# A change to a kernel

A Trainium2 kernel in raw Bass. Each change is traced through the code before it is run; then its result is given, and at the end why.

## The inputs

From the reference program:

~~~python
kernel_name = 'mk_flamingo_gated_d2_seqx_r4_841d1a'
~~~

The reference program's inputs, by name, type and shape:

~~~text
x: float32 [16, 256, 256]
ctx_1024: float32 [16, 77, 256]
g_xattn: float32 [2]
g_ffn: float32 [2]
L0_xattn_Wq: float32 [256, 256]
L0_xattn_bq: float32 [256]
L0_xattn_Wk: float32 [256, 16]
L0_xattn_bk: float32 [16]
L0_xattn_Wv: float32 [256, 16]
L0_xattn_bv: float32 [16]
L0_ffn_ln_gamma: float32 [256]
L0_ffn_ln_beta: float32 [256]
L0_ffn_mu: float32 [256, 16, 16]
L0_ffn_scale: float32 [1]
L0_ffn_w1: float32 [16, 256, 64]
L0_ffn_b1: float32 [16, 64]
L0_ffn_w2: float32 [16, 64, 256]
L0_ffn_b2: float32 [16, 256]
L1_xattn_w1: float32 [256, 1024]
L1_xattn_b1: float32 [1024]
L1_xattn_w2: float32 [1024, 256]
L1_xattn_b2: float32 [256]
L1_xattn_g1: float32 [256]
L1_xattn_beta1: float32 [256]
L1_xattn_g2: float32 [256]
L1_xattn_beta2: float32 [256]
L1_xattn_g3: float32 [256]
L1_xattn_beta3: float32 [256]
L1_ffn_gate_w: float32 [8, 256]
L1_ffn_W1: float32 [8, 384, 256]
L1_ffn_W2: float32 [8, 256, 192]
L1_ffn_Ws1: float32 [768, 256]
L1_ffn_Ws2: float32 [256, 384]
~~~

## The kernel

This version passes the check below. Parts that the changes do not touch are left out, as marked.

~~~python
from contextlib import ExitStack
import concourse.bass as bass
from concourse import mybir
F32 = mybir.dt.float32
F32R = mybir.dt.float32r
F16 = mybir.dt.float16
BF16 = mybir.dt.bfloat16
U32 = mybir.dt.uint32
ALU = mybir.AluOpType
ACT = mybir.ActivationFunctionType
AX = mybir.AxisListType
P = 128
NB, S, D = 16, 256, 256
TT = S // P
KD = D // P
# ... lines 16 to 19 left out
SLOTS = NE0 * NS0
# ... lines 21 to 27 left out
TB = 512
NBLK = NB * S // TB
BT = TB // P
NT = NB * S // P
TOKENS = NB * S
# ... lines 33 to 36 left out
FILL = ROWS // P // (NB - 1)
# ... lines 38 to 40 left out
    def __init__(self, sem, per=1, step=1):
        self.sem, self.per, self.step = sem, per, step
def need(eng, sig, b, count=None):
    count = sig.per if count is None else count
    eng.wait_ge(sig.sem, (b * sig.per + count) * sig.step)
def alone(eng):
    eng.nop(nofuse=True)
def reuse(eng, sig, b, count=None):
    if isinstance(b, int) and b == 0:
        return
    count = sig.per if count is None else count
    eng.wait_ge(sig.sem, (b * sig.per + (count - sig.per)) * sig.step)
# ... lines 53 to 59 left out
def reuse2(eng, sig, b, count=None):
# ... lines 61 to 64 left out
def run(eng, order, steps, n):
    behind = max(step[0] for step in order)
    def turn(first):
        for stage, name, *part in order:
            b = first - stage
            if name in steps and not (isinstance(b, int) and (b < 0 or b >= n)):
                steps[name](b, *part)
    for t in range(behind + 1):
        turn(t)
    with eng.Fori(behind, n - 1) as i:
        turn(i + 1)
    for t in range(n, n + behind):
        turn(t)
# ... lines 78 to 83 left out
class Kernel:
# ... lines 85 to 87 left out
    def sb(self, ctx, name, shape, dt=F32):
        return ctx.enter_context(self.nc.sbuf_tensor(name, shape, dt))
    def ps(self, ctx, name, shape, dt=F32):
        return ctx.enter_context(self.nc.psum_tensor(name, shape, dt))
    def sig(self, ctx, name, per=1, step=1):
        sem = ctx.enter_context(self.nc.semaphore(name))
        self.used.append(sem.num)
        return Signal(sem, per, step)
# ... lines 96 to 104 left out
    def build(self):
# ... lines 106 to 108 left out
        with ExitStack() as whole:
            self.X = self.sb(whole, "x_all", [P, NB, TT, D])
# ... lines 111 to 114 left out
            with ExitStack() as moe:
                self.CT = self.sb(moe, "combineT_all", [P, NB, TT, S])
                self.SL = self.sb(moe, "slots_all", [P, KD, NB, SLOTS])
                self.rcomb = self.sb(moe, "combine_scale_all", [P, NB, TT])
# ... lines 119 to 126 left out
                with ExitStack() as mlp:
# ... lines 128 to 132 left out
                    self.rows = self.sb(mlp, "f_rows", [P, 7, D])
# ... lines 134 to 145 left out
    def phase_a(self, c):
        nc, ins = self.nc, self.ins
        X, CT, SL, ident = self.X, self.CT, self.SL, self.ident
        sb = lambda n, s, d=F32: self.sb(c, n, s, d)
        sig = lambda n, per=1, step=1: self.sig(c, n, per, step)
# ... lines 151 to 163 left out
        mu = sb("mu", [P, KD, SLOTS])
        mu_sq = sb("mu_sq", [P, KD, SLOTS])
# ... lines 166 to 168 left out
        mu_unit = sb("mu_unit", [P, KD, SLOTS])
# ... lines 170 to 172 left out
        vall = sb("v_all", [L, NB, HD])
        vstat = sb("v_and_one", [L, 2 * HD])
        z = sb("z", [P, TT, D])
        zT = sb("zT", [P, KD, S])
        qT = sb("qT", [P, KD, S])
# ... lines 178 to 189 left out
        rs2 = sb("rs2", [P, TT])
        xg = sb("xg", [P, TT, D])
        xn = sb("xn", [P, TT, D])
# ... lines 193 to 199 stand in the diff
        erec = sb("erec", [P, 2, TT])
        comb = sb("comb", [P, TT, SLOTS])
        dispT = sb("dispT", [P, TT, S])
        disp = sb("disp", [P, TT, SLOTS])
# ... lines 204 to 208 left out
        psR = self.ps(c, "ps_turned", [P, 512])
        psL = self.ps(c, "ps_logits", [P, 2, 256])
        psM = self.ps(c, "ps_logitsT", [P, 2, 256])
# ... lines 212 to 217 left out
        mu_diag_done, mu_bc_mm, mu_done = sig("mu_diag_done"), sig("mu_bc_mm"), sig("mu_done")
        v_out, kv_mm, kb_done = sig("v_out"), sig("kv_mm"), sig("kb_done")
        st1, mv1_done, rs1_step, z_done = sig("st1"), sig("mv1_done"), sig("rs1_step", 2), sig("z_done")
        zt_mm, zt_ev, q_mm, q_ev = sig("zt_mm"), sig("zt_ev"), sig("q_mm"), sig("q_ev")
        sc_mm, mx_done, sub_done, exp_done = sig("sc_mm", 4), sig("mx_done", 4), sig("sub_done", 4), sig("exp_done", 4)
        pt_mm, pt_ev = sig("pt_mm", 4), sig("pt_ev", 4)
# ... lines 224 to 230 stand in the diff
        ct_mm, ct_ev, dt_mm, dt_ev, sl_mm, sl_ev = sig("ct_mm"), sig("ct_ev"), sig("dt_mm"), sig("dt_ev"), sig("sl_mm"), sig("sl_ev")
        expert_loads = [(self.w1, ins["w1_pairs"].rearrange("(k p) (q h) -> p k q h", p=P, h=P)),
                        (self.w2, ins["L0_ffn_w2"].rearrange("(q j) h d -> (j h) q d", j=2)),
# ... lines 234 to 254 stand in the diff
                sp.dma_start(at(X, b), ins["x"].rearrange("b (t p) d -> p b t d", p=P)[:, b] if isinstance(b, int)
                             else at(ins["x"].rearrange("b (t p) d -> p b t d", p=P), b)).then_inc(x_in.sem, 16)
            def load_ctx(b):
# ... lines 258 to 265 left out
            with sp.Fori(1, NB) as b:
# ... lines 267 to 273 left out
            sp.wait_ge(rows_cleared.sem, 16 * (NB - 1))
        def probT_part(eng, copy, b, u):
# ... lines 276 to 280 left out
            copy(dst, psT[0:L].rearrange("k g q -> k q g")).then_inc(pt_ev.sem, 1)
        @block.gpsimd
        def _(pool):
# ... lines 284 to 307 left out
            def rstd1(b):
# ... lines 309 to 313 left out
            def v_load(b):
# ... lines 315 to 318 left out
            def rstd2(b):
                need(pool, mv2_done, b)
                alone(pool)
                pool.tensor_scalar(rs2[:], mv2[:, :, 1], 1.0 + LN_EPS, LN_EPS * LN_EPS, ALU.mult, ALU.add)\
                    .then_inc(rs2_step.sem, 1)
                need(pool, rs2_step, b, 1)
# ... lines 325 to 331 stand in the diff
                pool.tensor_tensor(ru[:], ru[:], self.minus_half[:, 0:TT], ALU.pow).then_inc(ru_step.sem, 1)
            run(pool, order, dict(rstd1=rstd1, v_load=v_load, rstd2=rstd2, runit=runit), NB)
        @block.scalar
        def _(act):
            nc.scalar.dma_start(X[:, 0], ins["x"].rearrange("b (t p) d -> p b t d", p=P)[:, 0]).then_inc(x_in.sem, 16)
            nc.scalar.dma_start(spread_rows[:], ins["row_consts"]).then_inc(row_in.sem, 16)
            nc.scalar.dma_start(self.gates[:], ins["gate_rows"]).then_inc(gate_in.sem, 16)
            act.wait_ge(gate_in.sem, 16)
            act.activation(self.gates[:], self.gates[:], ACT.Tanh).then_inc(gate_done.sem, 1)
            act.wait_ge(filled.sem, 1)
            act.wait_ge(const_in.sem, 16)
            def zT_out(b):
                need(act, zt_mm, b)
                reuse(act, q_mm, b)
                act.copy(zT[:].rearrange("p k s -> p (k s)"), psA[:]).then_inc(zt_ev.sem, 1)
            def q_out(b):
                need(act, q_mm, b)
                reuse(act, sc_mm, b)
                for k in range(KD):
                    ins_ = act.activation(qT[:, k, :], psA[:, k * S:(k + 1) * S], ACT.Identity, bias=bq[:, k:k + 1])
                ins_.then_inc(q_ev.sem, 1)
            def kv_move(b):
                need(act, kv_mm, b)
                reuse(act, kb_done, b)
                act.copy(kT[:], psA[:, 0:L])
                act.copy(at2(vall, b), psA[0:L, P:P + HD]).then_inc(v_out.sem, 1)
            def values_out(b, w):
                need(act, pv_mm, b, w + 1)
                reuse(act, back_mm, b)
# ... lines 361 to 372 stand in the diff
                for t in range(TT):
                    ins_ = act.mul(dispT[:, t, :], dispT[:, t, :], erec[:, 1, t:t + 1])
                ins_.then_inc(dn_done.sem, 1)
            def exps(b, u):
                need(act, sub_done, b, u + 1)
                act.activation(prob[:, u % 2], prob[:, u % 2], ACT.Exp, scale=float(D) ** -0.5,
                               bias=exp_bias[:, 0:1]).then_inc(exp_done.sem, 1)
            def squares(b):
                need(act, xn_done, b)
                reuse(act, ss_done, b)
                reuse(act, ru_step, b, 1)
                for t in range(TT):
                    ins_ = act.activation(sq[:, t, :], xn[:, t, :], ACT.Square, accum_out=ss[:, t:t + 1])
# ... lines 386 to 399 stand in the diff
                need(act, nm_done, b, 2)
                reuse(act, dt_mm, b)
                reuse(act, rec_done, b, 2)
                for t in range(TT):
                    ins_ = act.activation(dispT[:, t, :], psM[:, t, :], ACT.Exp, bias=negmax[:, 1, t:t + 1],
                                          accum_out=esum[:, 1, t:t + 1])
                ins_.then_inc(de_done.sem, 1)
            def combineT_out(b):
                need(act, ct_mm, b)
                act.copy(at(CT, b), psR[:].rearrange("p (k s) -> p k s", k=TT)).then_inc(ct_ev.sem, 1)
            def disp_out(b):
                need(act, dt_mm, b)
                reuse(act, sl_mm, b)
                act.copy(disp[:].rearrange("p k s -> p (k s)"), psR[:]).then_inc(dt_ev.sem, 1)
            def slots_out(b):
                need(act, sl_mm, b)
                for k in range(KD):
# ... lines 417 to 423 stand in the diff
        @block.vector
        def _(dve):
            dve.wait_ge(mu_in.sem, 16)
# ... lines 427 to 435 left out
            dve.wait_ge(mu_bc_mm.sem, 1)
            dve.wait_ge(row_in.sem, 16)
            dve.wait_ge(const_in.sem, 16)
            dve.scalar_tensor_tensor(out=mu_unit[:], in0=mu[:], scalar=scale0[:, 0:1],
                                     in1=spread(psB[:, 0:SLOTS].rearrange("p (a s) -> p a s", a=1), 1, KD), op0=ALU.mult, op1=ALU.mult)\
               .then_inc(mu_done.sem, 1)
            def kv_out(b):
                need(dve, v_out, b)
                reuse(dve, sc_mm, b)
                dve.scalar_tensor_tensor(out=kblock[:], in0=spread(kT[:].rearrange("p (a l) -> p a l", a=1), 1, UG // 2),
                                         scalar=bk[:, 0:1], in1=spread(hmask[:].rearrange("p (g a) -> p g a", a=1), 2, L),
# ... lines 447 to 459 left out
            def ln1_stats(b):
                need(dve, x_in, b)
                stats(b, at(X, b), bs1, st1, z_done)
            def ln1_mean(b):
                aggregate(b, bs1, mv1, st1, mv1_done)
            def ln1_apply(b):
                need(dve, rs1_step, b)
                reuse(dve, zt_mm, b)
                x = at(X, b)
                for t in range(TT):
                    last = dve.tensor_scalar(z[:, t, :], x[:, t, :], mv1[:, t, 0:1], rs1[:, t:t + 1], ALU.subtract, ALU.mult)
                last.then_inc(z_done.sem, 1)
            score_groups = psS[:, :, 0:UG // 2 * L].rearrange("p c (g l) -> p c g l", l=L)
            def row_max(b, u):
                need(dve, sc_mm, b, u + 1)
                dve.tensor_reduce(mx[:].rearrange("p (c g) -> p c g", c=2), score_groups, AX.X, ALU.max)\
                   .then_inc(mx_done.sem, 1)
            def scores_out(b, u):
# ... lines 478 to 482 left out
                dve.tensor_tensor(prob[:, u % 2].rearrange("p (c g) l -> p c g l", c=2), score_groups,
                                  spread(mx[:].rearrange("p (c g a) -> p c g a", c=2, a=1), 3, L),
                                  ALU.subtract).then_inc(sub_done.sem, 1)
            def probT_out(b, u):
# ... lines 487 to 489 left out
            def out_rec(b, tile):
                need(dve, back_mm, b, tile + 1)
                dve.reciprocal(orec[:, tile, :], per_head(tile)[:, :, HD]).then_inc(o_step.sem, 1)
            def out_scale(b, tile):
# ... lines 494 to 497 left out
            def x1(b):
                need(dve, o_step, b)
                dve.tensor_tensor(at(X, b), at(X, b), oprod[:].rearrange("p t g d -> p t (g d)"), ALU.add).then_inc(x1_done.sem, 1)
            def ln2_stats(b):
                need(dve, x1_done, b)
                stats(b, at(X, b), bs2, st2, xn_done)
            def ln2_mean(b):
                aggregate(b, bs2, mv2, st2, mv2_done)
            def ln2_center(b):
                x = at(X, b)
                need(dve, mv2_done, b)
                for t in range(TT):
                    last = dve.scalar_tensor_tensor(out=xg[:, t, :], in0=x[:, t, :], scalar=mv2[:, t, 0:1], in1=gam0,
                                                    op0=ALU.subtract, op1=ALU.mult)
                last.then_inc(xg_done.sem, 1)
            def ln2_scale(b):
                need(dve, rs2_step, b)
                need(dve, xg_done, b)
                reuse(dve, sl_mm, b)
                reuse(dve, ss_done, b)
                for t in range(TT):
                    last = dve.scalar_tensor_tensor(out=xn[:, t, :], in0=xg[:, t, :], scalar=rs2[:, t:t + 1], in1=bet0,
# ... lines 520 to 528 stand in the diff
                dve.tensor_reduce(negmax[:, 1, :], psM[:], AX.X, ALU.max, negate=True).then_inc(nm_done.sem, 1)
            def normalise(b):
                need(dve, ce_done, b)
# ... lines 532 to 534 left out
            def comb_scale(b):
                need(dve, rec_done, b)
                dve.tensor_scalar(at2(self.rcomb, b), erec[:, 0, :], self.gates[:, 2:3], None, ALU.mult)
            run(dve, order, dict(kv_out=kv_out, ln1_stats=ln1_stats, ln1_apply=ln1_apply, row_max=row_max, scores_out=scores_out,
                                 probT_out=probT_out, x1=x1, out_rec=out_rec, out_scale=out_scale, ln1_mean=ln1_mean, ln2_mean=ln2_mean,
                                 neg_maxT=neg_maxT, comb_scale=comb_scale, ln2_stats=ln2_stats, ln2_center=ln2_center, ln2_scale=ln2_scale,
                                 neg_max=neg_max, normalise=normalise), NB)
        @block.tensor
        def _(pe):
            def mm(out, lhsT, rhs, start=True, stop=True):
                return pe.matmul(out, lhsT, rhs, start=start, stop=stop)
            pe.wait_ge(filled.sem, 1)
            pe.wait_ge(mu_sq_done.sem, 1)
            for h in range(KD):
                for k in range(KD):
                    last = mm(psA[:, h * 256:h * 256 + P], mu_sq[:, k, h * P:(h + 1) * P], ones[:], k == 0, k == KD - 1)
            last.then_inc(mu_ss_mm.sem, 1)
            pe.wait_ge(mu_diag_done.sem, 1)
            for h in range(KD):
                last = mm(psB[:, h * P:(h + 1) * P], ones[:], mu_diag[:, h, :])
            last.then_inc(mu_bc_mm.sem, 1)
            pe.wait_ge(mu_done.sem, 1)
            pe.wait_ge(const_in.sem, 16)
            def turn4(dst, src):
                for k in range(2):
                    for t in range(2):
                        last = pe.transpose(dst[:, k * S + t * P:k * S + (t + 1) * P], src[:, t, k * P:(k + 1) * P], ident[:])
                return last
            def kv(b):
                need(pe, ctx_in, b)
                reuse2(pe, o_step, b)
                for k in range(KD):
                    mm(psA[:, 0:L], wk[:, k, :], ctxT[:, k, 0:L], k == 0, k == KD - 1)
                for k in range(KD):
                    last = mm(psA[0:L, P:P + HD], ctxT[:, k, 0:L], wv[:, k, 0:HD], k == 0, k == KD - 1)
                last.then_inc(kv_mm.sem, 1)
            def turn_z(b):
                need(pe, z_done, b)
                need(pe, v_out, b)
                turn4(psA, z).then_inc(zt_mm.sem, 1)
            def queries(b):
                need(pe, zt_ev, b)
                for m in range(KD):
                    for k in range(KD):
                        last = mm(psA[:, m * S:(m + 1) * S], wq[:, k, m * P:(m + 1) * P], zT[:, k, :], k == 0, k == KD - 1)
                last.then_inc(q_mm.sem, 1)
            def scores(b, u):
# ... lines 582 to 588 left out
                for h in range(2):
                    rows = slice(h * P // 2, (h + 1) * P // 2)
                    last = mm(psS[:, h, 0:UG // 2 * L], qT[rows, chunk, tile * P:(tile + 1) * P],
                              kblock[rows].rearrange("p g l -> p (g l)"))
                last.then_inc(sc_mm.sem, 1)
            def turn_p(b, u):
# ... lines 595 to 603 left out
            def values(b, w):
# ... lines 605 to 608 left out
                for j in range(4):
                    last = mm((psA[:], psB)[w][j * 2 * HD:(j + 1) * 2 * HD, :], vstat[:], heads[:, w, j])
                last.then_inc(pv_mm.sem, 1)
            def turn_values(b, tile):
                need(pe, vt_ev, b)
                for w in range(2):
                    for i in range(2):
                        n = 2 * w + i
                        last = pe.transpose((psA[:], psB)[tile][:, n * P:(n + 1) * P],
# ... lines 618 to 626 stand in the diff
                for t in range(TT):
# ... lines 628 to 640 stand in the diff
            def turn_disp(b):
                need(pe, dn_done, b)
                need(pe, ct_ev, b)
# ... lines 644 to 656 stand in the diff
        sb = lambda n, s, d=F32: self.sb(c, n, s, d)
        sig = lambda n, per=1, step=1: self.sig(c, n, per, step)
        w1, w2, b1, b2 = self.w1, self.w2, self.b1, self.b2
        wst = sb("f_w_stage", [P, 2, FF])
        hT = [sb(f"e_hT{j}", [P, NB * NS0]) for j in range(2)]
        psH = [self.ps(c, f"ps_hidden{j}", [P, 512]) for j in range(2)]
        psO = [[self.ps(c, f"ps_slot_out{j}{i}", [P, KD, NB, NS0]) for i in range(2)] for j in range(2)]
# ... lines 664 to 669 left out
        row_loads = [(self.rows[:, n, :], row(ins[name])) for n, name in enumerate(names)] + [(self.fb1[:], ins["fb1_cols"])]
# ... lines 671 to 690 left out
        def _(act):
            def hidden_out(q):
# ... lines 693 to 695 left out
                act.activation(hT[q % 2][:], psH[q % 2][:, 0:NB * NS0], ACT.Gelu, bias=b1[:, q:q + 1]).then_inc(h_ev.sem, 1)
            def odd_out(q):
                e = 2 * q + 1
                act.wait_ge(o_mm.sem, q + 1)
                for k in range(KD):
                    last = act.activation(SL[:, k, :, e * NS0:(e + 1) * NS0], psO[q % 2][1][:, k], ACT.Identity, bias=b2[:, k, e:e + 1])
                last.then_inc(odd_ev.sem, 1)
            hidden_out(0)
            for q in range(1, PAIRS + 1):
# ... lines 705 to 707 left out
                if q % 2:
                    n = q // 2
                    act.wait_ge(wst_in.sem, 16 * (n + 1))
                    act.copy(stages[n][1], stage(n, stages[n][0])).then_inc(wh_done.sem, 1)
        @block.vector
        def _(dve):
            for q in range(PAIRS):
# ... lines 715 to 719 left out
                if q % 2:
                    src, hi, lo = stages[q // 2]
                    dve.wait_ge(wh_done.sem, q // 2 + 1)
                    dve.tensor_tensor(lo, stage(q // 2, src), hi.bitcast(F32), ALU.subtract).then_inc(wl_done.sem, 1)
        @block.tensor
        def _(pe):
            half = lambda i: slice(i * H0, (i + 1) * H0)
            def hidden(q):
                if q >= 2:
                    pe.wait_ge(h_ev.sem, q - 1)
                for k in range(KD):
                    for i in range(2):
                        e = 2 * q + i
                        last = pe.matmul(psH[q % 2][half(i), 0:NB * NS0], w1[:, k, q, half(i)], SL[:, k, :, e * NS0:(e + 1) * NS0],
# ... lines 734 to 750 left out
    def phase_c(self, c):
        nc, ins = self.nc, self.ins
        X, CT, SL, ident = self.X, self.CT, self.SL, self.ident
        sb = lambda n, s, d=F32: self.sb(c, n, s, d)
        sig = lambda n, per=1, step=1: self.sig(c, n, per, step)
        ISQ = float(D) ** -0.5
        YW = D + 2
        w1h, w1l, w2h, w2l, fb1, rows = self.f1h, self.f1l, self.f2h, self.f2l, self.fb1, self.rows
# ... lines 759 to 761 left out
        combT = sb("combT", [P, TT, S])
        slT = sb("slT", [P, KD, SLOTS])
# ... lines 764 to 767 left out
        yT = sb("yT", [P, KD, S])
        E = sb("sa_exp", [P, 3, P])
        r1, y1 = sb("r1", [P, TT, D]), sb("y1", [P, TT, D])
        y1T = sb("y1T", [P, KD, S])
# ... lines 772 to 774 left out
        y2h, y2l = sb("y2T_hi", [P, KD, S], F32R), sb("y2T_lo", [P, KD, S], F32R)
        hf = sb("f_hidden", [P, 2, 2, S])
        hh, hl = sb("f_hidden_hi", [P, 2, 2, S], F32R), sb("f_hidden_lo", [P, 2, 2, S], F32R)
# ... lines 778 to 780 left out
        for n in ("l3", "la", "lb", "lc"):
            lns[n] = dict(bs=sb(f"bs_{n}", [P, TT, 6]), mv=sb(f"mv_{n}", [P, TT, 2]), rs=sb(f"rs_{n}", [P, TT]),
# ... lines 783 to 790 left out
        psH = self.ps(c, "c_hidden", [P, 2, 2, S])
# ... lines 792 to 804 left out
        SELF, CROSS, MLP, LAST = range(4)
        order = [(SELF, "slot_outputs"), (MLP, "mlp_in", 0), (SELF, "so_out"), (CROSS, "y1_center"), (SELF, "mix"),
# ... lines 807 to 822 left out
        def _(sp):
# ... lines 824 to 840 left out
            with sp.Fori(1, NB - 1) as b:
                load_ctx(b)
                load(b + 1)
            load_ctx(NB - 1)
# ... lines 845 to 849 left out
        def _(pool):
# ... lines 851 to 873 left out
            def y2_bias(b):
                need(pool, lns["lb"]["done"], b)
                reuse(pool, r3_done, b)
                pool.tensor_tensor(y2b[:], y2[:], spread(rows[:, 6:7, :], 1, TT), ALU.add).then_inc(y2b_done.sem, 1)
# ... lines 878 to 885 left out
            run(pool, order, dict(rstd3=lambda b: rstd("l3", b), shift3=shift3, rstd_a=lambda b: rstd("la", b), rstd_b=lambda b: rstd("lb", b),
                                  rstd_c=lambda b: rstd("lc", b), y2_bias=y2_bias, hidden_hi=hidden_hi), NB)
        @block.scalar
        def _(act):
            act.wait_ge(bias_done.sem, 1)
            flat = lambda t_: t_[:].rearrange("p k s -> p (k s)")
            def so_out(b):
                need(act, so_mm, b)
                reuse(act, mix_mm, b)
                act.copy(flat(so), psT[:]).then_inc(so_ev.sem, 1)
            def yT_out(b):
                need(act, yt_mm, b)
                reuse(act, sa_mm, b)
                act.copy(flat(yT), psT[:]).then_inc(yt_ev.sem, 1)
            def y1T_out(b):
                need(act, y1t_mm, b)
                reuse(act, ca_mm, b)
                act.copy(flat(y1T), psT2[:]).then_inc(y1t_ev.sem, 1)
            def pcT_out(b):
                need(act, pct_mm, b)
                reuse(act, cao_mm, b)
                act.copy(pcT[:], psT2[0:L, 0:TT * P]).then_inc(pct_ev.sem, 1)
            def y2_hi(b):
# ... lines 909 to 911 left out
                act.copy(flat(y2h), psT2[:]).then_inc(y2h_ev.sem, 1)
            def y0(b):
                l, x = lns["l3"], at(X, b)
# ... lines 915 to 917 left out
                for t in range(TT):
                    last = act.activation(y[:, t, 0:D], x[:, t, :], ACT.Identity, bias=nmr[:, t:t + 1], scale=l["rs"][:, t:t + 1])
                last.then_inc(l["done"].sem, 1)
            def sa_exps(b):
                need(act, sa_mm, b)
                reuse(act, sao_mm, b)
                act.activation(E[:].rearrange("p a q -> p (a q)"), psS[:, 0:3 * P], ACT.Exp, bias=bias16[:, 0:1], scale=ISQ)\
                   .then_inc(sa_exp.sem, 1)
            def ca_exps(b):
# ... lines 927 to 929 left out
                for t in range(TT):
                    last = act.activation(pc[:, t, :], psC[:, t * P:t * P + L], ACT.Exp, bias=small["cbias"][:, t:t + 1],
                                          scale=ISQ, accum_out=small["csum"][:, t:t + 1])
                last.then_inc(ca_exp.sem, 1)
            def hidden_out(b, q):
# ... lines 935 to 939 left out
                for j in range(2):
                    c_ = 2 * q + j
                    last = act.activation(hf[:, q % 2, j, :], psH[:, q % 2, j, :], ACT.Relu, bias=fb1[:, c_:c_ + 1])
                last.then_inc(h_ev.sem, 1)
            run(act, order, dict(so_out=so_out, yT_out=yT_out, y1T_out=y1T_out, pcT_out=pcT_out, y2_hi=y2_hi,
                                 sa_exps=sa_exps, y0=y0, ca_exps=ca_exps, hidden_out=hidden_out), NB)
        @block.vector
        def _(dve):
# ... lines 948 to 963 left out
            def center(name, b, src, g):
                l = lns[name]
                need(dve, l["mvd"], b)
                for t in range(TT):
                    last = dve.scalar_tensor_tensor(out=l["xg"][:, t, :], in0=src[:, t, :], scalar=l["mv"][:, t, 0:1],
                                                    in1=rows[:, g, :], op0=ALU.subtract, op1=ALU.mult)
                last.then_inc(l["xgd"].sem, 1)
            def scale(name, b, dst, g):
# ... lines 972 to 974 left out
                for t in range(TT):
                    last = dve.scalar_tensor_tensor(out=dst[:, t, :], in0=l["xg"][:, t, :], scalar=l["rs"][:, t:t + 1],
                                                    in1=rows[:, g + 1, :], op0=ALU.mult, op1=ALU.add)
                last.then_inc(l["done"].sem, 1)
            def x2(b):
                need(dve, mix_mm, b)
                x, rc = at(X, b), at2(self.rcomb, b)
# ... lines 982 to 985 left out
            def stats_3(b):
                need(dve, x2_done, b)
                stats("l3", b, at(X, b))
# ... lines 989 to 1009 left out
            def ca_max(b):
                need(dve, ca_mm, b)
                reuse(dve, cm_done, b)
                dve.tensor_reduce(small["cmax"][:], psC[:, 0:2 * P].rearrange("p (t l) -> p t l", t=TT)[:, :, 0:L], AX.X,
# ... lines 1014 to 1033 left out
            def y2_lo(b):
                need(dve, y2h_ev, b)
                dve.tensor_tensor(y2l[:].rearrange("p k s -> p (k s)"), psT2[:], y2h[:].bitcast(F32).rearrange("p k s -> p (k s)"),
                                  ALU.subtract).then_inc(y2l_ev.sem, 1)
            def hidden_lo(b, q):
                need(dve, hh_done, b, q + 1)
                dve.tensor_tensor(hl[:, q % 2], hf[:, q % 2], hh[:, q % 2].bitcast(F32), ALU.subtract).then_inc(hl_done.sem, 1)
# ... lines 1041 to 1048 left out
            def x3(b):
                x = at(X, b)
# ... lines 1051 to 1080 left out
            run(dve, order, dict(x2=x2, stats_3=stats_3, mean_3=mean_3, mask=mask, sums1=sums1,
# ... lines 1082 to 1085 left out
                                 y3_scale=y3_scale, x3=x3), NB)
        @block.tensor
        def _(pe):
            def mm(out, lhsT, rhs, start=True, stop=True):
                return pe.matmul(out, lhsT, rhs, start=start, stop=stop)
# ... lines 1091 to 1094 left out
            def turn4(dst, src):
                for k in range(2):
                    for t in range(2):
                        last = pe.transpose(dst[:, k * S + t * P:k * S + (t + 1) * P], src[:, t, k * P:(k + 1) * P], ident[:])
                return last
            def slot_outputs(b):
# ... lines 1101 to 1103 left out
                turn4(psT, SL[:, :, b, :] if isinstance(b, int) else slT).then_inc(so_mm.sem, 1)
            def mix(b):
# ... lines 1106 to 1108 left out
                for t in range(TT):
                    for k in range(TT):
                        last = mm(psO[:, t * D:(t + 1) * D], weights[:, k, t * P:(t + 1) * P], so[:, k, :], k == 0, k == TT - 1)
                last.then_inc(mix_mm.sem, 1)
            def turn_y(b):
                need(pe, lns["l3"]["done"], b)
                turn4(psT, y).then_inc(yt_mm.sem, 1)
            def sa_scores(b):
                need(pe, yt_ev, b)
                reuse(pe, sa_exp, b)
                for k in range(KD):
                    mm(psS[:, 0:S], yT[:, k, 0:P], yT[:, k, :], k == 0, k == KD - 1)
# ... lines 1121 to 1123 left out
            def sa_out(b):
# ... lines 1125 to 1128 left out
                mm(psT[:, 0:YW], E[:, 2, :], y[:, 1, :], False, True).then_inc(sao_mm.sem, 1)
            def turn_y1(b):
                need(pe, lns["la"]["done"], b)
                reuse(pe, y2l_ev, b)
                turn4(psT2, y1).then_inc(y1t_mm.sem, 1)
# ... lines 1134 to 1151 left out
            def turn_y2(b):
                need(pe, lns["lb"]["done"], b)
                turn4(psT2, y2).then_inc(y2t_mm.sem, 1)
# ... lines 1155 to 1181 left out
    def phase_d(self, c):
        nc, ins, ident = self.nc, self.ins, self.ident
        sb = lambda n, s, d=F32: self.sb(c, n, s, d)
        sig = lambda n, per=1, step=1: self.sig(c, n, per, step)
        X = self.X[:].rearrange("p (j a) t d -> p j (a t) d", j=NBLK)
# ... lines 1187 to 1195 left out
        beforeb, onesb = sb("before", [P, P], BF16), sb("ones_b", [P, P], BF16)
# ... lines 1197 to 1218 left out
        before, numbers = hf[:, 0, 0:P], hf[:, 1, :].bitcast(mybir.dt.int32)
# ... lines 1220 to 1227 left out
        psT, psR = self.ps(c, "m_turned", [P, TB]), self.ps(c, "m_router", [P, BT, P])
# ... lines 1229 to 1240 left out
        up_mm, silu_ev, mul_done, hh_done, hl_done, dn_mm, res_done = (sig(f"m_{n}") for n in ("up_mm", "silu", "mul", "hh", "hl", "dn_mm", "res"))
# ... lines 1242 to 1258 left out
        def _(sp):
# ... lines 1260 to 1279 left out
            for c_, b in enumerate(TURN):
# ... lines 1281 to 1283 left out
                if c_ >= 1:
                    sp.wait_ge(sum_done.sem, 2 * c_)
                    sp.dma_start(Y[:, TURN[c_ - 1]], X[:, TURN[c_ - 1]]).then_inc(o_out.sem, 16)
            sp.wait_ge(sum_done.sem, 2 * NBLK)
            sp.dma_start(Y[:, TURN[-1]], X[:, TURN[-1]]).then_inc(o_out.sem, 16)
# ... lines 1289 to 1343 left out
        def _(act):
            def shared_hi(n):
                act.copy(sh[:, n, :], self.stage_shared(n)).then_inc(wsh_done.sem, 1)
            def expert_hi(e):
                if e >= 1:
                    act.wait_ge(stage_in[e % 2].sem, 16 * ((e + 1) // 2))
                act.copy(eh[:, e, :], self.stage_expert(e)).then_inc(weh_done.sem, 1)
# ... lines 1351 to 1361 left out
            def zf_out(f, k):
# ... lines 1363 to 1366 left out
                act.copy(zf[:, k, :], psT[:]).then_inc(zf_ev.sem, 1)
            def z_hi(b):
# ... lines 1369 to 1372 left out
                act.copy(zh[:, j % 2], zf[:]).then_inc(zh_done.sem, 1)
            def silu(m):
                act.wait_ge(up_mm.sem, m + 1)
                if m >= 2:
                    act.wait_ge(mul_done.sem, m - 1)
                act.activation(sg[:, m % 2, :], psG[:, m % 2, :], ACT.Silu).then_inc(silu_ev.sem, 1)
            def hidden_hi(m):
                act.wait_ge(mul_done.sem, m + 1)
                if m >= 3:
                    act.wait_ge(dn_mm.sem, m - 2)
                act.copy(hh[:, m % 3, :], hf[:, m % 2, :]).then_inc(hh_done.sem, 1)
# ... lines 1384 to 1412 left out
            act.activation(topd[:], topd[:], ACT.Exp).then_inc(gate_exp.sem, 1)
            def x_zhi(i):
# ... lines 1415 to 1417 left out
                act.copy(zh[:, i % 2, :, 0:P], xZ[i % 2]).then_inc(xh_done.sem, 1)
# ... lines 1419 to 1423 left out
            def x_hi(i):
# ... lines 1425 to 1427 left out
                act.copy(hh[:, i % 3, 0:2 * P], xH[:, i % 2, 0:2 * P]).then_inc(xhh_done.sem, 1)
            def x_out(i):
# ... lines 1430 to 1432 left out
                act.copy(xo[:, i % 3, :], xY[:, i % 2, 0, :]).then_inc(xo_ev.sem, 1)
# ... lines 1434 to 1447 left out
            def z_turned(q, k):
                j = len(FIRST) + q
                act.wait_ge(zt_mm.sem, 2 * NBLK + 2 * q + k + 1)
                act.copy(zh[:, j % 2, k, :], (psT[:], psR[:].rearrange("p t q -> p (t q)"))[k]).then_inc(zh_done.sem, 1)
# ... lines 1452 to 1460 left out
        def _(dve):
            def shared_lo(n):
                dve.wait_ge(wsh_done.sem, n + 1)
                dve.tensor_tensor(sl[:, n, :], self.stage_shared(n), sh[:, n, :].bitcast(F32), ALU.subtract).then_inc(wsl_done.sem, 1)
            def expert_lo(e):
                dve.wait_ge(weh_done.sem, e + 1)
                dve.tensor_tensor(el[:, e, :], self.stage_expert(e), eh[:, e, :].bitcast(F32), ALU.subtract).then_inc(wel_done.sem, 1)
# ... lines 1468 to 1501 left out
            def places(f):
# ... lines 1503 to 1511 left out
                dve.tensor_reduce(slot_f[:], picked[:], AX.X, ALU.add).then_inc(place_done.sem, 1)
# ... lines 1513 to 1516 left out
            def z_lo(b):
                j = FIRST.index(b)
                dve.wait_ge(zh_done.sem, j + 1)
                dve.tensor_tensor(zl[:, j % 2], zf[:], zh[:, j % 2].bitcast(F32), ALU.subtract).then_inc(zl_done.sem, 1)
            def hidden(m):
# ... lines 1522 to 1524 left out
                dve.tensor_tensor(hf[:, m % 2, :], psU[:, m % 2, :], sg[:, m % 2, :], ALU.mult).then_inc(mul_done.sem, 1)
            def hidden_lo(m):
                dve.wait_ge(hh_done.sem, m + 1)
                dve.tensor_tensor(hl[:, m % 3, :], hf[:, m % 2, :], hh[:, m % 3, :].bitcast(F32), ALU.subtract).then_inc(hl_done.sem, 1)
# ... lines 1529 to 1538 left out
            def tile_table():
# ... lines 1540 to 1548 left out
                dve.tensor_reduce(tiles[:], rungs, AX.X, ALU.add).then_inc(t_step.sem, 1)
# ... lines 1550 to 1553 left out
                dve.tensor_reduce(upto[:], tri[:], AX.X, ALU.add).then_inc(t_step.sem, 1)
# ... lines 1555 to 1558 left out
                dve.tensor_reduce(owner[:], past, AX.X, ALU.add).then_inc(t_step.sem, 1)
# ... lines 1560 to 1562 left out
                dve.tensor_reduce(gone[:], past, AX.X, ALU.add).then_inc(t_step.sem, 1)
# ... lines 1564 to 1577 left out
                dve.tensor_reduce(owner_pack[:], shifted, AX.X, ALU.add).then_inc(t_step.sem, 1)
                dve.wait_ge(t_step.sem, 15)
                dve.tensor_copy(pack_i[:], owner_pack[:]).then_inc(table.sem, 1)
                dve.tensor_tensor(topd[:], top[:], spread(top[:, :, 0:1], 2, 8), ALU.subtract).then_inc(table.sem, 1)
# ... lines 1582 to 1629 left out
            def x_zlo(i):
                dve.wait_ge(xh_done.sem, i + 1)
                dve.tensor_tensor(zl[:, i % 2, :, 0:P], xZ[i % 2], zh[:, i % 2, :, 0:P].bitcast(F32), ALU.subtract).then_inc(xl_done.sem, 1)
# ... lines 1633 to 1640 left out
            def x_hlo(i):
                dve.wait_ge(xhh_done.sem, i + 1)
                dve.tensor_tensor(hl[:, i % 3, 0:P], xH[:, i % 2, 0:P], hh[:, i % 3, 0:P].bitcast(F32), ALU.subtract)
                dve.tensor_tensor(hh[H0:P, i % 3, P:2 * P], xH[H0:P, i % 2, P:2 * P], hh[H0:P, i % 3, P:2 * P].bitcast(F32),
                                  ALU.subtract).then_inc(xhl_done.sem, 1)
# ... lines 1646 to 1658 left out
            dve.tensor_reduce(tsum[:], topd[:], AX.X, ALU.add).then_inc(gate_w.sem, 1)
# ... lines 1660 to 1672 left out
            def combine(c_):
# ... lines 1674 to 1694 left out
        def _(pe):
            pe.wait_ge(gate_in.sem, 16)
            pe.wait_ge(made.sem, 2)
            def turn_z(f, k):
# ... lines 1699 to 1707 left out
            def logits(f):
# ... lines 1709 to 1725 left out
            def up(m):
# ... lines 1727 to 1729 left out
                if m >= 2:
                    pe.wait_ge(mul_done.sem, m - 1)
# ... lines 1732 to 1900 left out
~~~

## The check

Each version is built for the chip and then run in the instruction-level simulator with its race detector on. The run must end, and the outputs must be finite and agree with the reference within bounds. A version can fail by a data race, a semaphore race, a deadlock, NaN or inf, wrong values, a read of memory that it has not written, or a refusal by the build. The simulator fills memory that was never written with NaN and refuses most reads of bytes that still belong to an earlier tile.

## Change 1, to the kernel above

~~~diff
--- before.py
+++ after.py
@@ -193,7 +193,7 @@
         sq = sb("sq", [P, TT, D])
         ss = sb("ss", [P, TT])
         ru = sb("ru", [P, TT])
-        xu = sb("xu", [P, TT, D])
+        lgs = sb("logits_scaled", [P, TT, SLOTS])
         xuT = sb("xuT", [P, KD, S])
         negmax = sb("negmax", [P, 2, TT])
         esum = sb("esum", [P, 2, TT])
@@ -224,7 +224,7 @@
         pv_mm, vt_ev, back_mm = sig("pv_mm", 2), sig("vt_ev", 2), sig("back_mm", 2)
         o_step, x1_done = sig("o_step", 4), sig("x1_done")
         st2, mv2_done, rs2_step, xg_done, xn_done = sig("st2"), sig("mv2_done"), sig("rs2_step", 2), sig("xg_done"), sig("xn_done")
-        ss_done, ru_step, xu_done = sig("ss_done"), sig("ru_step", 2), sig("xu_done")
+        ss_done, ru_step, lgs_done = sig("ss_done"), sig("ru_step", 2), sig("lgs_done")
         xut_mm, xut_ev, lg_mm, lt_mm = sig("xut_mm"), sig("xut_ev"), sig("lg_mm"), sig("lt_mm")
         nm_done, ce_done, de_done = sig("nm_done", 2), sig("ce_done"), sig("de_done")
         rec_done, dn_done = sig("rec_done", 2), sig("dn_done")
@@ -234,21 +234,21 @@
                         (self.b1[:], ins["b1_cols"]), (self.b2[:], ins["b2_cols"])]
         block = c.enter_context(nc.Block())
         PRE, MID, OUT, MIX = range(4)
-        order = [(PRE, "ln1_stats"), (OUT, "probT_act", 3), (OUT, "turn_p", 3), (MID, "scores", 0), (OUT, "values", 0),
-                 (MIX, "turn_xu"), (PRE, "ln1_mean"), (MID, "row_max", 0), (MID, "scores_out", 0), (OUT, "values_out", 0),
-                 (MIX, "xuT_out"), (OUT, "values", 1), (PRE, "ln1_apply"), (MID, "row_max", 1), (MID, "scores", 1),
-                 (MIX, "neg_max"), (OUT, "out_rec", 0), (OUT, "values_out", 1), (MID, "exps", 0), (MIX, "combine"),
-                 (MID, "exps", 1), (MID, "scores_out", 1), (MIX, "dispatch"), (MIX, "combineT_out"), (MIX, "logits"),
-                 (OUT, "turn_values", 0), (OUT, "out_scale", 0), (MIX, "neg_maxT"), (MIX, "logitsT"),
-                 (OUT, "turn_values", 1), (MID, "scores", 2), (OUT, "out_rec", 1), (OUT, "out_scale", 1),
-                 (MIX, "normalise"), (MIX, "disp_scale"), (MID, "probT_act", 0), (MIX, "turn_comb"), (MID, "row_max", 2),
-                 (MID, "scores_out", 2), (OUT, "x1"), (MID, "turn_p", 0), (PRE, "kv"), (MIX, "comb_scale"),
-                 (PRE, "kv_move"), (OUT, "ln2_stats"), (MID, "row_max", 3), (MIX, "turn_disp"), (MID, "scores", 3),
-                 (MIX, "disp_out"), (MID, "exps", 2), (OUT, "ln2_mean"), (MID, "turn_p", 1), (MID, "probT_act", 1),
-                 (PRE, "zT_out"), (PRE, "turn_z"), (MID, "scores_out", 3), (OUT, "ln2_center"), (MID, "exps", 3),
-                 (MIX, "slots_out"), (MIX, "slot_inputs"), (OUT, "squares"), (PRE, "rstd1"), (PRE, "q_out"), (OUT, "unit"),
-                 (OUT, "ln2_scale"), (MID, "turn_p", 2), (MID, "probT_out", 2), (OUT, "rstd2"), (MID, "v_load"),
-                 (OUT, "runit"), (PRE, "kv_out"), (PRE, "queries")]
+        order = [(MID, "scores", 0), (MID, "row_max", 0), (MIX, "xuT_out"), (OUT, "values_out", 0), (MID, "scores_out", 0),
+                 (OUT, "values", 0), (PRE, "ln1_stats"), (OUT, "probT_act", 3), (MIX, "turn_xu"), (OUT, "turn_p", 3),
+                 (PRE, "ln1_mean"), (MID, "exps", 0), (MID, "row_max", 1), (MID, "scores_out", 1), (MID, "scores", 1),
+                 (PRE, "ln1_apply"), (MIX, "logits"), (MIX, "neg_max"), (MIX, "logits_out"), (OUT, "values_out", 1),
+                 (MIX, "combine"), (OUT, "values", 1), (MIX, "neg_maxT"), (MIX, "dispatch"), (MIX, "turn_logits"),
+                 (OUT, "out_rec", 0), (OUT, "out_scale", 0), (OUT, "out_rec", 1), (OUT, "turn_values", 0), (MID, "exps", 1),
+                 (MIX, "normalise"), (OUT, "out_scale", 1), (MIX, "combineT_out"), (MIX, "disp_scale"),
+                 (MID, "probT_act", 0), (MID, "row_max", 2), (PRE, "kv_move"), (MID, "scores_out", 2),
+                 (OUT, "turn_values", 1), (MIX, "turn_comb"), (PRE, "zT_out"), (MID, "scores", 2), (PRE, "rstd1"),
+                 (MID, "turn_p", 0), (OUT, "x1"), (PRE, "kv"), (MIX, "turn_disp"), (OUT, "ln2_stats"), (MID, "row_max", 3),
+                 (OUT, "rstd2"), (MIX, "disp_out"), (OUT, "ln2_mean"), (MID, "scores", 3), (PRE, "turn_z"),
+                 (MID, "exps", 2), (MID, "probT_act", 1), (PRE, "q_out"), (MID, "v_load"), (MID, "turn_p", 1),
+                 (PRE, "queries"), (MIX, "slots_out"), (MID, "exps", 3), (MID, "probT_act", 2), (OUT, "runit"),
+                 (MIX, "slot_inputs"), (MID, "scores_out", 3), (OUT, "ln2_center"), (OUT, "squares"), (PRE, "kv_out"),
+                 (MIX, "comb_scale"), (OUT, "ln2_scale"), (MID, "turn_p", 2)]
         @block.sync
         def _(sp):
             def load_x(b):
@@ -325,7 +325,7 @@
                 pool.tensor_tensor(rs2[:], rs2[:], self.minus_half[:, 0:TT], ALU.pow).then_inc(rs2_step.sem, 1)
             def runit(b):
                 need(pool, ss_done, b)
-                reuse(pool, xu_done, b)
+                reuse(pool, lgs_done, b)
                 alone(pool)
                 pool.tensor_scalar(ru[:], ss[:], L2_EPS * L2_EPS, None, ALU.max).then_inc(ru_step.sem, 1)
                 need(pool, ru_step, b, 1)
@@ -361,12 +361,13 @@
                 act.copy(turned[:, w], (psA[:], psB)[w]).then_inc(vt_ev.sem, 1)
             def probT_act(b, u):
                 probT_part(act, act.copy, b, u)
-            def unit(b):
+            def logits_out(b):
+                need(act, lg_mm, b)
                 need(act, ru_step, b)
-                reuse(act, xut_mm, b)
-                for t in range(TT):
-                    ins_ = act.mul(xu[:, t, :], xn[:, t, :], ru[:, t:t + 1])
-                ins_.then_inc(xu_done.sem, 1)
+                reuse(act, lt_mm, b)
+                for t in range(TT):
+                    ins_ = act.mul(lgs[:, t, :], psL[:, t, :], ru[:, t:t + 1])
+                ins_.then_inc(lgs_done.sem, 1)
             def disp_scale(b):
                 need(act, rec_done, b)
                 need(act, de_done, b)
@@ -386,14 +387,14 @@
                 ins_.then_inc(ss_done.sem, 1)
             def xuT_out(b):
                 need(act, xut_mm, b)
-                reuse(act, lt_mm, b)
+                reuse(act, lg_mm, b)
                 act.copy(xuT[:].rearrange("p k s -> p (k s)"), psR[:]).then_inc(xut_ev.sem, 1)
             def combine(b):
                 need(act, nm_done, b, 1)
                 reuse(act, ct_mm, b)
                 reuse(act, rec_done, b, 1)
                 for t in range(TT):
-                    ins_ = act.activation(comb[:, t, :], psL[:, t, :], ACT.Exp, bias=negmax[:, 0, t:t + 1],
+                    ins_ = act.activation(comb[:, t, :], lgs[:, t, :], ACT.Exp, bias=negmax[:, 0, t:t + 1],
                                           accum_out=esum[:, 0, t:t + 1])
                 ins_.then_inc(ce_done.sem, 1)
             def dispatch(b):
@@ -417,7 +418,7 @@
                     dst = SL[:, k, b, :] if isinstance(b, int) else SL[:, k, bass.ds(b, 1), :].rearrange("p a s -> p (a s)")
                     ins_ = act.copy(dst, psL[:, k, :])
                 ins_.then_inc(sl_ev.sem, 1)
-            run(act, order, dict(kv_move=kv_move, zT_out=zT_out, q_out=q_out, exps=exps, probT_act=probT_act, unit=unit, disp_scale=disp_scale,
+            run(act, order, dict(kv_move=kv_move, zT_out=zT_out, q_out=q_out, exps=exps, probT_act=probT_act, logits_out=logits_out, disp_scale=disp_scale,
                                  values_out=values_out, squares=squares,
                                  xuT_out=xuT_out, combine=combine, dispatch=dispatch, combineT_out=combineT_out,
                                  disp_out=disp_out, slots_out=slots_out), NB)
@@ -520,9 +521,9 @@
                                                     op0=ALU.mult, op1=ALU.add)
                 last.then_inc(xn_done.sem, 1)
             def neg_max(b):
-                need(dve, lg_mm, b)
+                need(dve, lgs_done, b)
                 reuse(dve, ce_done, b)
-                dve.tensor_reduce(negmax[:, 0, :], psL[:], AX.X, ALU.max, negate=True).then_inc(nm_done.sem, 1)
+                dve.tensor_reduce(negmax[:, 0, :], lgs[:], AX.X, ALU.max, negate=True).then_inc(nm_done.sem, 1)
             def neg_maxT(b):
                 need(dve, lt_mm, b)
                 reuse(dve, de_done, b)
@@ -618,9 +619,9 @@
                                             turned[:, w, i * S + tile * P:i * S + (tile + 1) * P], ident[:])
                 last.then_inc(back_mm.sem, 1)
             def turn_xu(b):
-                need(pe, xu_done, b)
+                need(pe, xn_done, b)
                 reuse(pe, dt_ev, b)
-                turn4(psR, xu).then_inc(xut_mm.sem, 1)
+                turn4(psR, xn).then_inc(xut_mm.sem, 1)
             def logits(b):
                 need(pe, xut_ev, b)
                 reuse(pe, sl_ev, b)
@@ -628,13 +629,10 @@
                     for k in range(KD):
                         last = mm(psL[:, t, :], xuT[:, k, t * P:(t + 1) * P], mu_unit[:, k, :], k == 0, k == KD - 1)
                 last.then_inc(lg_mm.sem, 1)
-            def logitsT(b):
-                need(pe, xut_ev, b)
+            def turn_logits(b):
+                need(pe, lgs_done, b)
                 reuse(pe, de_done, b)
-                for h in range(2):
-                    for k in range(KD):
-                        last = mm(psM[:, h, :], mu_unit[:, k, h * P:(h + 1) * P], xuT[:, k, :], k == 0, k == KD - 1)
-                last.then_inc(lt_mm.sem, 1)
+                turn4(psM[:].rearrange("p k s -> p (k s)"), lgs).then_inc(lt_mm.sem, 1)
             def turn_comb(b):
                 need(pe, ce_done, b)
                 turn4(psR, comb).then_inc(ct_mm.sem, 1)
@@ -644,13 +642,12 @@
                 turn4(psR, dispT).then_inc(dt_mm.sem, 1)
             def slot_inputs(b):
                 need(pe, dt_ev, b)
-                need(pe, ce_done, b)
                 for k in range(KD):
                     for t in range(TT):
                         last = mm(psL[:, k, :], xn[:, t, k * P:(k + 1) * P], disp[:, t, :], t == 0, t == TT - 1)
                 last.then_inc(sl_mm.sem, 1)
             run(pe, order, dict(kv=kv, turn_z=turn_z, queries=queries, scores=scores, turn_p=turn_p, values=values, turn_values=turn_values,
-                                turn_xu=turn_xu, logits=logits, logitsT=logitsT, turn_comb=turn_comb, turn_disp=turn_disp,
+                                turn_xu=turn_xu, logits=logits, turn_logits=turn_logits, turn_comb=turn_comb, turn_disp=turn_disp,
                                 slot_inputs=slot_inputs), NB)
     def phase_b(self, c):
         nc, ins, SL = self.nc, self.ins, self.SL
~~~

### Trace

1. The diff, hunk by hunk.
   - Buffers: `xu` [P,TT,D] becomes `lgs` [P,TT,SLOTS].
   - Semaphores: `xu_done` becomes `lgs_done`, still one per batch.
   - `order` is rewritten. `unit` and `logitsT` go, `logits_out` and `turn_logits` come, and `probT_act` 2 replaces `probT_out` 2.
   - `runit` reuses on `lgs_done`.
   - `logits_out` writes lgs from psL times ru.
   - `xuT_out` reuses on `lg_mm`.
   - `combine` and `neg_max` read lgs instead of psL.
   - `turn_xu` transposes xn.
   - `turn_logits` transposes lgs into psM.
   - `slot_inputs` loses its `ce_done` wait.
   - The ACT and PE step dicts are renamed to match.

2. Shapes and space. `turn4(psR, comb)` reads 2x128 columns from [P,TT,SLOTS], and psL is [P,2,256]. The full-tile reduce into negmax and the mul imply SLOTS = 256. lgs then takes 2 KiB per partition, exactly as xu did, so space does not grow. psM is 512 fp32, one bank, and `psM[:].rearrange("p k s -> p (k s)")` has the same form as the existing calls. psL is read by ACT and psM is written by PE, both legal.

3. Arithmetic. Old logits were (xn·ru)·mu_unit; new ones are (xn·mu_unit)·ru. ru is per token, and tokens are the partitions of psL, so `ru[:, t:t + 1]` scales correctly. Does psM keep its layout? `turn4` puts slot chunk k of token tile t at columns k*S+t*P. The old `psM[:, h, :]` held slot chunk h by 256 tokens. They are identical.

4. lgs hazards. For batch b the write waits for `lg_mm` and `ru_step`. `neg_max` needs `lgs_done`, `turn_logits` needs `lgs_done`, and `combine` needs `nm_done` 1, which follows `neg_max` and so follows `lgs_done`; the ACT read-after-write therefore has a semaphore path. Overwrite by b+1:
   - `reuse(act, lt_mm, b)` covers the PE reader.
   - `combine(b)` waited on `nm_done`, which covers the DVE reader.
   - `combine(b)` itself is earlier on ACT than `slots_out(b)`, whose `sl_ev` `logits(b+1)` waits for, and `logits_out(b+1)` waits for that `lg_mm`.

5. ru and ss. `runit(b)` rewrites ru while `logits_out(b-1)` may read it. `reuse(pool, lgs_done, b)` waits for b. At turn t=5, runit is b=3 and needs `lgs_done` 3, given by `logits_out(2)`, MIX of that same turn. ACT reaches it long before `squares(3)`, which runit also needs. `squares` waits `ru_step` >= 2b-1, the first step of `runit(b-1)`. No cycle.

6. psL. Does removing `ce_done` from `slot_inputs` expose the bank? The last reader is now `logits_out`. PE has already passed `need(pe, lgs_done, b)` in `turn_logits` before it reaches `slot_inputs`. `logits(b+1)` has `reuse(pe, sl_ev, b)`. Closed, for collisions too.

7. psM, psR, xuT and xn.
   - psM: `turn_logits(b)` waits for `de_done` of b-1. That dispatch had waited for `nm_done` 2, so both psM readers are finished.
   - psR: turn_xu waits `dt_ev` of b-1. turn_comb follows logits, which waited `xut_ev`. turn_disp waits `ct_ev`.
   - xuT: only `logits` reads it now, so `lg_mm` suffices.
   - xn: `ln2_scale(b+1)` waits `sl_mm` of b, and PE runs turn_xu and slot_inputs in that order, so completion of the later matmul covers the earlier.

8. Queues in a full turn, t=6 (PRE 6, MID 5, OUT 4, MIX 3).
   - PE: scores0, values0, turn_xu, turn_p3, scores1, logits, values1, turn_logits, turn_values0, turn_values1, turn_comb, scores2, turn_p0, kv, turn_disp, scores3, turn_z, turn_p1, queries, slot_inputs, turn_p2.
   - ACT: xuT_out, values_out0, probT3, exps0, logits_out, values_out1, combine, dispatch, exps1, combineT_out, disp_scale, probT0, kv_move, zT_out, disp_out, exps2, probT1, q_out, slots_out, exps3, probT2, squares.
   - DVE: row_max0, scores_out0, ln1_stats, ln1_mean, row_max1, scores_out1, ln1_apply, neg_max, neg_maxT, out_rec0, out_scale0, out_rec1, normalise, out_scale1, row_max2, scores_out2, x1, ln2_stats, row_max3, ln2_mean, scores_out3, ln2_center, kv_out, comb_scale, ln2_scale.
   - Pool: rstd1, rstd2, v_load, runit.

9. Deadlock, first half. xuT_out waits for turn_xu, whose xn(3) came from turn 5. turn_p3 needs exps3(4), also turn 5. exps0 needs scores_out0. scores1 needs scores_out0's release of psS. logits then needs xut_ev; logits_out, neg_max, turn_logits, neg_maxT and dispatch form a forward chain. turn_values0 needs values_out1, ACT's next item after logits_out. out_rec0 and out_rec1 need the two adjacent PE turns. normalise needs combine. combineT_out waits for turn_comb, which needs only combine. No cycle.

10. Second half. probT0 waits for turn_p0, behind scores2, which needs scores_out1. kv needs o_step, reached by DVE at out_scale1 without later ACT work. kv_move then frees turn_z through `v_out`. Before turn_z, PE has turn_disp (disp_scale and combineT_out are done) and scores3 (scores_out2, whose prob slot 0 is freed by turn_p0). zT_out, then disp_out, probT1 (turn_p1), q_out (queries), slots_out (slot_inputs needs `dt_ev`, already past). exps3 needs scores_out3, whose slot 1 was freed by turn_p1. probT2 needs turn_p2: exps2 and probT1 are behind it. squares waits for ln2_scale: kv_out needs `v_out` and scores3, rs2 comes from rstd2 after ln2_mean, and slot_inputs has passed. The turn completes.

11. Does values 0 ahead of turn_p 3 block PE? The wait in `values` is left out. Printed lines: `qT[rows, chunk, ...]` takes one chunk's rows, and `heads[:, w, j]` takes one w of `probT` in four j of two heads each. If units 0 and 1 fill w=0, it needs units 0 and 1 only, both evacuated in turn 5. The numbering of u itself is not printed, so some doubt stays.

12. `probT_out` 2 moving to ACT: `.then_inc(pt_ev.sem, 1)` sits in the shared `probT_part`, so each batch still gives four increments, now from one engine in order 0, 1, 2, then 3 next turn. PE turns them in that order. The unused DVE definition is harmless, since `run` looks up only names in `order`. out_rec and out_scale keep their relative order, so the four `o_step` counts are unchanged.

13. Shared psA. values0(4) overwrites queries(5) output. scores0(5), still first on PE, reads qT that q_out produced; its wait line is left out, and the old order had the same relation. kv still follows both turn_values.
    - erec: comb_scale moves late, yet ln2_scale after it on DVE gives `xn_done`, which turn_xu, xuT_out and so the `ce_done` of the next normalise follow.
    - mv2 and rs2: ln2_scale(b-1) waited `rs2_step` before ln2_mean(b), so Pool's read of mv2 is over.

14. Ends. At t=3 MIX has b=0 and the reuses return. At t=18 only MIX 15 runs; its inputs xn and ru come from turn 17. Every wait is already met or on the chains of steps 9 and 10.

15. Weighing. Nothing printed fails. The riskiest new access is `slot_inputs` writing psL without `ce_done`, closed by `need(pe, lgs_done, b)` in `turn_logits`. The remaining risk is the omitted `values` wait, which would show as a deadlock. The forecast is a pass.

Verdict before the run: it passes the check (chance of passing: 86 in 100).

### Result

The version passed the check. It also gave the right result on a Trainium2 chip.

## Why change 1 passed

A near version deadlocked:

~~~text
DeadlockException: Deadlock detected!
simulate(): machine quiescent with 49 timeline(s) still parked — deadlock:
  core 0 I-1384: parked on SemWait { wait: SyncWait { sync_type: semaphore, id: 148, ant_name: Some("lgs_done"), wait_mode: sem_ge_imm, wait_value: Some(1), wait_reg: None }, receive_overhead_ns: 29 }
  core 0 I-14027: parked on SemWait { wait: SyncWait { sync_type: semaphore, id: 120, ant_name: Some("kv_mm"), wait_mode: sem_ge_reg, wait_value: None, wait_reg: Some("SP_SP___fori_56_i_snap_59") }, receive_overhead_ns: 0 }
  core 0 I-159: parked on SemWait { wait: SyncWait { sync_type: semaphore, id: 142, ant_name: Some("mv2_done"), wait_mode:
~~~

From that version to this one (the hunks that bear on the fault; 9 others are left out):

~~~diff
--- before.py
+++ after.py
@@ -237,19 +235,19 @@
         block = c.enter_context(nc.Block())
         PRE, MID, OUT, MIX = range(4)
-        order = [(PRE, "ln1_stats"), (OUT, "probT_act", 3), (OUT, "turn_p", 3), (MID, "scores", 0), (OUT, "values", 0),
-                 (MIX, "turn_xu"), (PRE, "ln1_mean"), (MID, "row_max", 0), (MID, "scores_out", 0), (OUT, "values_out", 0),
-                 (MIX, "xuT_out"), (MIX, "xnT_lo"), (OUT, "values", 1), (PRE, "ln1_apply"), (MID, "row_max", 1), (MID, "scores", 1),
-                 (MIX, "neg_max"), (OUT, "out_rec", 0), (OUT, "values_out", 1), (MID, "exps", 0), (MIX, "combine"),
-                 (MID, "exps", 1), (MID, "scores_out", 1), (MIX, "dispatch"), (MIX, "combineT_out"), (MIX, "logits"),
-                 (OUT, "turn_values", 0), (OUT, "out_scale", 0), (MIX, "neg_maxT"), (MIX, "logits_out"), (MIX, "turn_logits"),
-                 (OUT, "turn_values", 1), (MID, "scores", 2), (OUT, "out_rec", 1), (OUT, "out_scale", 1),
-                 (MIX, "normalise"), (MIX, "disp_scale"), (MID, "probT_act", 0), (MIX, "turn_comb"), (MID, "row_max", 2),
-                 (MID, "scores_out", 2), (OUT, "x1"), (MID, "turn_p", 0), (PRE, "kv"), (MIX, "comb_scale"),
-                 (PRE, "kv_move"), (OUT, "ln2_stats"), (MID, "row_max", 3), (MIX, "turn_disp"), (MID, "scores", 3),
-                 (MIX, "disp_out"), (MID, "exps", 2), (OUT, "ln2_mean"), (MID, "turn_p", 1), (MID, "probT_act", 1),
-                 (PRE, "zT_out"), (PRE, "turn_z"), (MID, "scores_out", 3), (OUT, "ln2_center"), (MID, "exps", 3),
-                 (MIX, "slots_out"), (MIX, "slot_inputs"), (OUT, "squares"), (PRE, "rstd1"), (PRE, "q_out"),
-                 (OUT, "ln2_scale"), (MID, "turn_p", 2), (MID, "probT_out", 2), (OUT, "rstd2"), (MID, "v_load"),
-                 (OUT, "runit"), (PRE, "kv_out"), (PRE, "queries")]
+        order = [(MID, "scores", 0), (MID, "row_max", 0), (MIX, "xuT_out"), (OUT, "values_out", 0), (MID, "scores_out", 0),
+                 (OUT, "values", 0), (PRE, "ln1_stats"), (OUT, "probT_act", 3), (MIX, "turn_xu"), (OUT, "turn_p", 3),
+                 (PRE, "ln1_mean"), (MID, "exps", 0), (MID, "row_max", 1), (MID, "scores_out", 1), (MID, "scores", 1),
+                 (PRE, "ln1_apply"), (MIX, "logits"), (MIX, "neg_max"), (MIX, "logits_out"), (OUT, "values_out", 1),
+                 (MIX, "combine"), (OUT, "values", 1), (MIX, "neg_maxT"), (MIX, "dispatch"), (MIX, "turn_logits"),
+                 (OUT, "out_rec", 0), (OUT, "out_scale", 0), (OUT, "out_rec", 1), (OUT, "turn_values", 0), (MID, "exps", 1),
+                 (MIX, "normalise"), (OUT, "out_scale", 1), (MIX, "combineT_out"), (MIX, "disp_scale"),
+                 (MID, "probT_act", 0), (MID, "row_max", 2), (PRE, "kv_move"), (MID, "scores_out", 2),
+                 (OUT, "turn_values", 1), (MIX, "turn_comb"), (PRE, "zT_out"), (MID, "scores", 2), (PRE, "rstd1"),
+                 (MID, "turn_p", 0), (OUT, "x1"), (PRE, "kv"), (MIX, "turn_disp"), (OUT, "ln2_stats"), (MID, "row_max", 3),
+                 (OUT, "rstd2"), (MIX, "disp_out"), (OUT, "ln2_mean"), (MID, "scores", 3), (PRE, "turn_z"),
+                 (MID, "exps", 2), (MID, "probT_act", 1), (PRE, "q_out"), (MID, "v_load"), (MID, "turn_p", 1),
+                 (PRE, "queries"), (MIX, "slots_out"), (MID, "exps", 3), (MID, "probT_act", 2), (OUT, "runit"),
+                 (MIX, "slot_inputs"), (MID, "scores_out", 3), (OUT, "ln2_center"), (OUT, "squares"), (PRE, "kv_out"),
+                 (MIX, "comb_scale"), (OUT, "ln2_scale"), (MID, "turn_p", 2)]
         @block.sync
         def _(sp):
~~~

The easiest thing to break was the new ring between ACT and DVE. `neg_max` has `need(dve, lgs_done, b)`. Only `logits_out` on ACT increments `lgs_done`. `combine`, also on ACT, has `need(act, nm_done, b, 1)`, which `neg_max` supplies.

The rule comes from the code and the Trainium skill's page on PSUM, which calls ScalarE's queue strict FIFO. `run` emits each engine's steps in `order`, so `logits_out` must stand before `combine` there. This version lists `(MIX, "logits"), (MIX, "neg_max"), (MIX, "logits_out")`, then `(MIX, "combine")`. Across the engines these waits run forward: `logits`, `logits_out`, `neg_max`, `combine`.

The near version lists `combine` and `dispatch` first and puts `logits_out` after `neg_maxT`. ACT then parks in `combine(0)` on `nm_done`, DVE parks in `neg_max(0)` on `lgs_done`, and `logits_out(0)` stays behind `combine(0)`. The message shows I-1384 on `lgs_done` with `wait_value: Some(1)`, the value for b = 0, first reached at t = 3. It is likely `neg_max(0)`; `turn_logits(0)` waits for the same value. The parked `kv_mm` and `mv2_done` waits are likely consequences. The hi/lo split also differs, but the cycle does not need it; the near version with only its order changed was not run.

The trace in hindsight. The forecast was right. Steps 8 and 9 decided it: the per-engine lists put `logits_out` ahead of `combine` on ACT, and the `lgs_done` and `nm_done` waits were followed as a forward chain. One detail is false: step 13 calls `scores` 0 "still first on PE", but in the old `order` `turn_p` 3 stood before it on PE. What the step needs, that `scores` 0 stands ahead of `values` 0 on PE, holds in both orders. Step 15 names the psL overwrite as the riskiest access, while the near version broke at the queue position that step 9 had closed.

Steps 9, 10, 11 and 13 lean on left-out lines, among them the waits of `scores`, `scores_out`, `turn_p`, `values`, `probT_part`, `out_scale`, `normalise` and `reuse2`. Step 11's head count and unit numbering are a guess. The pass settles the deadlock doubt for this order in the simulator, and the chip run gave the right result; neither confirms that numbering.

To carry over. When a change inserts a producer step on an in-order engine whose result returns to that engine through another engine's wait, write out each queue and check that the producer stands before the step that waits for the return.
